# Batched cross-attention over 1601 keys, aligned second attention, and routed experts

A Trainium2 kernel in raw Bass, and a series of changes to it. Each change is traced through the code, then its result is given.

The eight batch items are handled as four pairs, with 64 queries per item, and each item attends to its own 1601 context rows, cut into 13 tiles of at most 128. PE transposes keys into `TR`, writes scores into `SC` and `ST`, and accumulates the weighted context in `ST`, while ACT and DVE move banks and compute the softmax with its maximum. A chain of steps per pair (`STEPS`) then does normalisation, a second attention whose gates and alignment share the buffer `res`, and expert routing; the chain of pair `p - 1` is interleaved with the scores and sums of pair `p`. Pair 0 is unrolled, pairs 1 and 2 run in a `Fori`, pair 3 is unrolled, and the last chains follow the list `ENDING`. Order between engines, and between most dependent operations of one engine (PE's accumulating matmuls follow program order), comes from named semaphores raised on completion and awaited by count.

## The inputs

The reference program's inputs, by name, type and shape:

~~~text
x: float32 [8, 64, 512]
ctx_1024: float32 [8, 1601, 512]
L0_xattn_Wq: float32 [512, 512]
L0_xattn_bq: float32 [512]
L0_xattn_Wk: float32 [512, 512]
L0_xattn_bk: float32 [512]
L0_xattn_Wv: float32 [512, 512]
L0_xattn_bv: float32 [512]
L0_attn_Wq: float32 [512, 512]
L0_attn_Wk: float32 [512, 512]
L0_attn_Wv: float32 [512, 512]
L0_attn_gq: float32 [32]
L0_attn_gk: float32 [32]
L0_attn_Wo: float32 [512, 512]
L0_attn_bo: float32 [512]
L0_attn_ln_w: float32 [512]
L0_attn_ln_b: float32 [512]
L0_ffn_gate_w: float32 [8, 512]
L0_ffn_w_gate: float32 [8, 256, 512]
L0_ffn_w_up: float32 [8, 256, 512]
L0_ffn_w_down: float32 [8, 512, 256]
~~~

## The kernel

This version passes the check below. Parts that the changes do not touch are left out, as marked.

~~~python
from contextlib import ExitStack
import concourse.bass as bass
from concourse import mybir
B, S, D = 8, 64, 512
KEYS = 1601
P = 128
DC = D // P
PAIRS = B // 2
FULL = KEYS // P
TAIL = KEYS - FULL * P
KT = FULL + 1
GT = 2
GROUPS = -(-KT // GT)
Q = 32
QUADS = P // Q
BLOCKS = GT * P // Q
SLOT_OF = {1: 0, 2: 1, 3: 2, 4: 0, 5: 1}
SPLIT_PARTS = ((1, 2), (3,), (4,), (5,))
EARLY = 2
TURN_FIRST = 6
CHUNKS = [(0, 4), (4, 8), (8, FULL), (FULL, KT)]
NCH = len(CHUNKS)
# ... lines 23 to 32 left out
    def tile(self, u):
        pos = u // GT + 1
        t = self.groups[pos] * GT + u % GT if pos < GROUPS else KT
        return t if t in self.tiles else None
    def split_at(self, u):
        pos = u // GT + 1
        return self.groups[pos] if u % GT == 0 and pos < GROUPS and self.groups[pos] in self.split else None
FIRST = Order((0, 4, 5, 6, 1, 2, 3), (1, 2, 3))
NEXT = Order((1, 2, 0, 3, 4, 5, 6), (1, 2, 3, 4, 5))
BIAS_AT = {8: (0, 2), 10: (2, 3), 12: (3, 4)}
HEADS, HD = 16, 32
HPC = P // HD
THRESH, SHARP = 0.29514, 15.0
EPS = 1e-5
NORM_EPS = 1e-12
E, I = 8, 256
IC = I // P
WIDE, NARROW = 64, 32
SLOTS = WIDE + NARROW
TILES = [[(P // WIDE * f + j, WIDE * j, WIDE) for j in range(P // WIDE)] for f in range(E * WIDE // P)]
TILES += [[(P // NARROW * f + j, NARROW * j, NARROW) for j in range(P // NARROW)] for f in range(E * NARROW // P)]
NT = len(TILES)
EROWS = 512
MAXR = -(-EROWS // SLOTS)
OWN = 2
NVEC = 4
ROWV = 2 * D + 2 * HD
STEPS = ("sum", "on", "y", "stats", "norm", "a2", "v", "q", "k", "kT", "turn", "align0", "align1", "bd", "gT", "col", "o",
         "hnorm", "h", "route", "rank")
BY_SCORES = {0: ("sum",), 1: ("on",), 2: ("y",), 3: ("stats",), 4: ("norm",), 5: ("a2",), 6: ("v", "q", "k"), 7: ("kT",),
             8: ("turn",), 9: ("align0",), 10: ("align1",), 11: ("bd", "gT"), 12: ("col",)}
BY_MAX = ("o",)
BY_SUMS = {1: ("hnorm", "h"), 2: ("route",), 3: ("rank",)}
LAST_SCORES = {0: ("sum",), 1: ("on",), 2: ("y",), 3: ("stats",), 4: ("norm",), 5: ("a2",), 6: ("v",), 8: ("q",)}
LAST_MAX = ("k",)
LAST_SUMS = {0: ("kT",), 2: ("turn",)}
_B, _L = PAIRS - 2, PAIRS - 1
ENDING = ((_L, "sum"), (_B, "align0"), (_L, "on"), (_B, "align1"), (_B, "bd"), (_L, "y"), (_L, "stats"), (_B, "gT"),
# ... lines 71 to 73 left out
FILL = {(_B, "col"): 10, (_L, "a2"): 4, (_L, "turn"): 4, (_L, "col"): 4, (_B, "h"): 6, (_B, "route"): 4, (_L, "h"): 4,
        (_L, "rank"): 4}
TOKEN_FILL = 25
NUM_MOVES = NCH // 2
AFTER = dict(zip(STEPS, STEPS[1:] + ("end",)))
LINKS = {"sum": 1, "stats": 2, "q": 1, "k": 1, "turn": 1, "o": 2, "route": 5, "rank": 2}
LINK_AT = {}
ATT_LINKS = 0
# ... lines 82 to 85 left out
SOFT_LINKS = NCH + 2
COUNT_LINKS = 3
ROUND_LINKS = 4 + NT
def program(nc, A):
    f32, f16, i32 = mybir.dt.float32, mybir.dt.float16, mybir.dt.int32
    ALU, ACT, AX = mybir.AluOpType, mybir.ActivationFunctionType, mybir.AxisListType
    scale = float(D) ** -0.5
    ctx = ExitStack()
    with ctx:
        def sb(name, shape, dt=f32):
            return ctx.enter_context(nc.sbuf_tensor(name + "_sb", shape, dt))
        def sem(name):
            return ctx.enter_context(nc.semaphore(name))
        CTX = sb("CTX", [P, 2 * KT * D])
        ctxb = CTX[:, :].rearrange("p (k t d) -> p k t d", k=2, t=KT)
        CT = sb("CT", [P, 2 * 2 * DC * GT * P])
        ctxT = CT[:, :].rearrange("p (a k c n) -> p a k c n", a=2, k=2, c=DC)
        iotaS = CT[:, 0:NT * P]
        PR = sb("PR", [P, KEYS + KT * P])
# ... lines 105 to 107 left out
        QK = sb("QK", [P, DC * B * S])
# ... lines 109 to 113 left out
        WV = sb("WV", [P, DC * D])
        wv = WV[:, :].rearrange("p (c n) -> p c n", c=DC)
        AW = sb("AW", [P, 3 * DC * D])
        awq, awk, awv = (AW[:, i * DC * D:(i + 1) * DC * D].rearrange("p (c n) -> p c n", c=DC) for i in range(3))
        AO = sb("AO", [P, DC * D])
        awo = AO[:, :].rearrange("p (c n) -> p c n", c=DC)
        WQK = sb("WQK", [P, 2 * DC * D])
# ... lines 121 to 124 left out
        XW = DC * 2 * I + IC * D
        FF = sb("FF", [P, OWN * XW])
# ... lines 127 to 136 left out
        wdn = [d.rearrange("p (c n) -> p c n", c=IC) for _, d in places]
        got = [AW[:, f * 2 * D:(f + 1) * 2 * D] for f in range(NT)]
        def tile(name):
            return sb(name, [P, D])
        qcur, qcurP = (sb(n, [P, DC, P]) for n in ("qcur", "qcurP"))
        xrow, x1_own, a2, sq, vs_own, qh, kh = (tile(n) for n in ("xrow", "x1", "a2", "sq", "vs", "qh", "kh"))
        rawT_own, normT_own = (sb(n, [P, DC, P]) for n in ("rawT", "normT"))
        x1_l, vs_l = (CT[:, NT * P + i * D:NT * P + (i + 1) * D] for i in range(2))
        rawT_l, normT_l = (CT[:, NT * P + i * D:NT * P + (i + 1) * D].rearrange("p (c n) -> p c n", c=DC) for i in range(2, 4))
        yout = [a2, kh]
        a2_l, sq_l, qh_l, kh_l = (QK[:, i * D:(i + 1) * D] for i in range(4))
        res = sb("res", [P, DC, HPC * S])
        qg, kg = (res[:, 2 * i:2 * i + 2, :].rearrange("p c (j d) -> p (c j) d", d=HD) for i in range(2))
        XR_own = sb("XR", [P, 2 * D])
        XR_l = CT[:, NT * P + 4 * D:NT * P + 6 * D]
        gwT = sb("gwT", [P, DC, E])
        vec = sb("vec", [P, NVEC, DC])
        rowv = sb("rowv", [P, ROWV])
        bv, bo = rowv[:, 0:D], rowv[:, D:2 * D]
        ident = sb("ident", [P, P])
        before = sb("before", [P, P], f16)
        ones16 = sb("ones16", [P, P], f16)
        token = sb("token", [P, PAIRS], f16)
        desc = sb("desc", [P, E])
        ebase = sb("ebase", [P, E])
# ... lines 162 to 188 left out
        def bank(name, n=1):
            return ctx.enter_context(nc.psum_tensor(name, [P, n * 512], f32))
        TR = [bank("TR0"), bank("TR1")]
        SC = bank("SC", 3)
        ST = bank("ST")
        AB = [bank("A0"), bank("A1")]
        def is_last(p):
            return isinstance(p, int) and p == PAIRS - 1
        def places_of(p):
            if is_last(p):
                return x1_l, vs_l, rawT_l, normT_l, XR_l, TR[0], TR[1]
            return x1_own, vs_own, rawT_own, normT_own, XR_own, AB[0], AB[1]
        def rows_of(p):
            return (a2_l, sq_l, qh_l, kh_l) if is_last(p) else (a2[:, :], sq[:, :], qh[:, :], kh[:, :])
        def gates_of(p):
            return rows_of(p)[3], rows_of(p)[2].rearrange("p (c n) -> p c n", c=DC)
        def v_bank(p):
            return SC[:, 0:D] if is_last(p) else places_of(p)[5][:, :]
        def gate_up(f):
            return AB[f % 2][:, 0:I], AB[f % 2][:, I:2 * I]
# ... lines 209 to 211 left out
        scratch = nc.dram_tensor("rows", (B * S, 2 * D), f32, kind="Internal").ap()
# ... lines 213 to 231 left out
        def earlier(eng, name, n):
            if not isinstance(n, int) or n > 0:
                eng.wait_ge(s[name], n)
        def earlier_last(eng, name, n):
            if isinstance(n, int) and n > 0:
                eng.wait_ge(s[name], n)
        def settle(eng):
            eng.sem_inc(s["passed"], 1)
        def turned_bank(bank):
            return bank[:, :].rearrange("p (c n) -> p c n", c=DC)
        def is_first(p):
            return isinstance(p, int) and p == 0
        def order_of(p):
            return FIRST if is_first(p) else NEXT
        def keys_moved(p, n):
            return n if is_first(p) else (len(NEXT.tiles) + NUM_MOVES) * p + (len(FIRST.tiles) - len(NEXT.tiles) + n)
        def numerators_moved(p, n):
            return keys_moved(p, len(order_of(p).tiles) + n)
        def split_turned(p, n):
            return 2 * n if is_first(p) else 2 * len(NEXT.split) * p + 2 * (len(FIRST.split) - len(NEXT.split) + n)
        def slot_free(eng, p, pos):
            earlier(eng, "scored", GROUPS * p + (pos - 1 if pos else 0))
        def move_keys(eng, copy, p, k, t):
            if t is None:
                return
# ... lines 257 to 259 left out
            slot_free(eng, p, pos)
            copy(ctxT[:, pos % 2, k, :, (t % GT) * P:(t % GT) * P + w], turned_bank(TR[k])[:, :, 0:w]).then_inc(s[f"moved{k}"], 1)
        def move_numerators(eng, copy, p, c):
            lo, hi = CHUNKS[c]
            w = P if c < NCH - 1 else TAIL
            eng.wait_ge(s[f"turned{c % 2}"], numerators_moved(p, c // 2 + 1))
            copy(probs[0:w, lo:hi, :], TR[c % 2][0:w, 0:(hi - lo) * P].rearrange("p (t q) -> p t q", q=P)).then_inc(s[f"moved{c % 2}"], 1)
        @block.sync
        def _(sp):
# ... lines 269 to 312 left out
            def load_weight(dst, name, signal):
                sp.dma_start(dst, A[name].rearrange("(c p) n -> p c n", p=P)).then_inc(s[signal], 16)
            def load_expert(e):
                sp.dma_start(wgu[e], A["wgu"][e]).then_inc(s_w[e], 16)
                sp.dma_start(wdn[e], A["wdn"][e]).then_inc(s_w[e], 16)
            def load_x(p):
                earlier(sp, "x1_made", p)
                sp.dma_start(xrow[:, :], A["x"][bass.ds(p * P, P), :]).then_inc(s["x_loaded"], 16)
            def store_rows(p):
                sp.wait_ge(s["xr_made"], p + 1)
                sp.dma_start(scratch[bass.ds(p * P, P), :], places_of(p)[4][:, :]).then_inc(s["xr_free"], 16)
# ... lines 324 to 341 left out
            sp.wait_ge(s["qk_made"], 2 * DC)
            sp.wait_ge(s["c_made"], 1)
            load_weight(awo, "awo", "awo_in")
            load_pair(1)
# ... lines 346 to 365 left out
        def _(pool):
            g = nc.gpsimd
            pool.dma_start(vec[:], A["vec"]).then_inc(s["vec_in"], 16)
            g.memset(nhalf[:], -0.5).then_inc(s["half_made"], 1)
            g.memset(ident[:], 0.0).then_inc(s["part_made"], 1)
# ... lines 371 to 384 left out
            g.iota(token[:], pattern=[[P, PAIRS]], base=1, channel_multiplier=1,
                   allow_small_or_imprecise_dtypes=True).then_inc(s["const_made"], 1)
            pool.dma_start(rowv[:], A["rowv"].partition_broadcast(P)).then_inc(s["rowv_in"], 16)
            pool.dma_start(gwT[:], A["gwT"]).then_inc(s["gwT_in"], 16)
            for i in range(2):
                pool.wait_ge(s["ln0_eps"], i + 1)
                g.tensor_tensor(rstd[:, 2 * i:2 * i + 2], rstd[:, 2 * i:2 * i + 2], nhalf[:, 0:2], ALU.pow).then_inc(s["ln0_pow"], 1)
            def pair_queries(p):
                pool.wait_ge(s["qk_moved"], DC if isinstance(p, int) and p == 0 else 2 * DC)
                earlier(pool, "scored", GROUPS * p)
                g.tensor_copy(qcur[:], qk[:, :, bass.ds(p * P, P)]).then_inc(s["qcur_made"], 1)
            def pair_bias(p):
                pool.wait_ge(s["c_moved"], 1)
                earlier(pool, "shift_made", p)
                g.tensor_copy(ccur[:], call[:, bass.ds(p, 1)]).then_inc(s["ccur_made"], 1)
            def add_bv(p):
                pool.wait_ge(s["x_loaded"], 16 * p + 16)
                g.tensor_tensor(xrow[:], xrow[:], bv, ALU.add).then_inc(s["xbv_made"], 1)
            def attention(p, step):
                x1, vs, rawT, normT, XR, A0, A1 = places_of(p)
                a2, sq, qh, kh = rows_of(p)
                gq, gqT = gates_of(p)
                if step == "norm":
                    pool.wait_ge(s["half_made"], 3)
                    pool.wait_ge(s["var1"], 3 * p + 3)
                    g.tensor_tensor(rstd[:, 0:3], rstd[:, 0:3], halves[:], ALU.pow).then_inc(s["pow1"], 1)
                elif step == "a2":
                    pool.wait_ge(s["a2_made"], p + 1)
                    g.tensor_tensor(x1[:, :], x1[:, :], bo, ALU.add).then_inc(s["x1b_made"], 1)
                elif step == "q":
                    pool.wait_ge(s["ssq"], p + 1)
                    g.tensor_tensor(rn[:, 0:HEADS], ss[:, 0:HEADS], nhalf[:, 0:HEADS], ALU.pow).then_inc(s["powq"], 1)
                elif step == "k":
                    earlier(pool, "resbd_made", 4 * p)
                    pool.wait_ge(s["qh_made"], p + 1)
                    g.tensor_tensor(qg, qh[:, :].rearrange("p (h d) -> p h d", h=HEADS),
                                    rowv[:, 2 * D:2 * D + HD].unsqueeze(1).to_broadcast([P, HEADS, HD]), ALU.mult).then_inc(s["qg_made"], 1)
                    pool.wait_ge(s["k_moved"], p + 1)
                    g.tensor_tensor(kg, kh[:, :].rearrange("p (h d) -> p h d", h=HEADS),
                                    rowv[:, 2 * D + HD:].unsqueeze(1).to_broadcast([P, HEADS, HD]), ALU.mult).then_inc(s["kg_made"], 1)
                    pool.wait_ge(s["ssk"], p + 1)
                    g.tensor_tensor(rn[:, HEADS:], ss[:, HEADS:], nhalf[:, HEADS:], ALU.pow).then_inc(s["powk"], 1)
                elif step == "turn":
                    pool.wait_ge(s["gates_made"], p + 1)
                    pool.wait_ge(s["v_moved"], p + 1)
                    v3 = vs[:, :].rearrange("p (h d) -> p h d", h=HEADS)
                    g.tensor_tensor(v3, v3, gates[:, HEADS:].unsqueeze(2).to_broadcast([P, HEADS, HD]), ALU.mult).then_inc(s["vp_made"], 1)
                elif step == "hnorm":
                    pool.wait_ge(s["var3"], p + 1)
                    g.tensor_tensor(rstd[:, 3:4], rstd[:, 3:4], nhalf[:, 0:1], ALU.pow).then_inc(s["pow3"], 1)
                elif step == "rank" and not is_last(p):
                    pool.wait_ge(s["rank_made"], p + 1)
                    g.tensor_tensor(onesum[:], onesum[:], onehot[:], ALU.add).then_inc(s["sum_hot"], 1)
            pair_queries(0)
            pair_bias(0)
# ... lines 440 to 482 left out
        def _(act):
            a = nc.scalar
            def move_x0(t):
                act.wait_ge(s["xnT_turned"], t + 1)
                a.copy(xnT[:, :, t * P:(t + 1) * P], turned_bank(TR[t % 2])).then_inc(s["xnT_made"], 1)
            act.wait_ge(s["bias_made"], 1)
            a.activation(primed[:], tbias[:], ACT.Exp)
            for half in range(2):
                if half == 0:
                    move_x0(0)
                    move_x0(1)
                    act.wait_ge(s["vec_in"], 16)
                for m in range(DC):
                    if half == 0 and m == DC - 1:
                        move_x0(2)
                        move_x0(3)
                    act.wait_ge(s["qp_made"], DC * half + m + 1)
                    a.activation(qpT[:, m, 2 * P * half:2 * P * (half + 1)], AB[m % 2][:, 0:2 * P], ACT.Identity,
                                 bias=vec[:, 0, m:m + 1]).then_inc(s["qp_moved"], 1)
            def move_qk(first, m):
                n = slice(0, P) if first else slice(P, PAIRS * P)
                act.wait_ge(s["qk_made"], (m if first else DC + m) + 1)
                a.copy(qk[:, m, n], AB[m % 2][:, n]).then_inc(s["qk_moved"], 1)
            for m in range(DC):
                move_qk(True, m)
            def next_queries(p, last, chunks=range(DC)):
                act.wait_ge(s["qk_moved"], 2 * DC)
                act.wait_ge(s["scored"], GROUPS * (p - 1) + last)
                for m in chunks:
                    for j in range(QUADS):
                        a.copy(qcurP[m * Q:(m + 1) * Q, j, :], qk[j * Q:(j + 1) * Q, m, bass.ds(p * P, P)]).then_inc(s["qcurP_made"], 1)
            def exponentials(p):
                act.wait_ge(s["shift_made"], p + 1)
# ... lines 516 to 520 left out
            def attention(p, step):
                x1, vs, rawT, normT, XR, A0, A1 = places_of(p)
                a2, sq, qh, kh = rows_of(p)
                gq, gqT = gates_of(p)
                if step == "sum":
                    act.wait_ge(s["rsum_made"], p + 1)
                    act.wait_ge(s["pv_chunk"], NCH * (p + 1))
                    a.activation(sq, ST[:, :], ACT.Identity, scale=esum[:, NCH + 1:NCH + 2]).then_inc(s["on_made"], 1)
                elif step == "on":
                    act.wait_ge(s["on_turned"], p + 1)
                    a.copy(rawT[:, :, :], turned_bank(A1)).then_inc(s["pvt_made"], 1)
                elif step == "a2":
                    act.wait_ge(s["a2_turned"], p + 1)
                    a.copy(rawT[:, :, :], turned_bank(A1)).then_inc(s["rawT_made"], 1)
                elif step == "v":
                    act.wait_ge(s["v_made"], p + 1)
                    act.wait_ge(s["ratio_made"], p + 1)
                    a.activation(vs[:, :], v_bank(p), ACT.Identity, scale=ratio[:, 0:1]).then_inc(s["v_moved"], 1)
                elif step == "q":
                    act.wait_ge(s["q_made"], p + 1)
                    a.activation(sq, A1[:, :], ACT.Square).then_inc(s["q_sq"], 1)
                elif step == "k":
                    act.wait_ge(s["k_made"], p + 1)
                    a.copy(kh, A0[:, :]).then_inc(s["k_moved"], 1)
                    act.wait_ge(s["ssq"], p + 1)
                    a.activation(sq, A0[:, :], ACT.Square).then_inc(s["k_sq"], 1)
                elif step == "kT":
                    act.wait_ge(s["k_turned"], p + 1)
                    a.copy(rawT[:, :, :], turned_bank(A0)).then_inc(s["kT_made"], 1)
                elif step == "turn":
                    act.wait_ge(s["q_turned"], p + 1)
                    for j in range(2):
                        q = slice(HD * j, HD * (j + 1))
                        a.copy(qmask[q, :, j, :], turned_bank(A1)[q, :, :]).then_inc(s["qmask_act"], 1)
                    act.wait_ge(s["gates_made"], p + 1)
                    a.copy(gq.rearrange("p (h d) -> p h d", h=HEADS),
                           gates[:, 0:HEADS].unsqueeze(2).to_broadcast([P, HEADS, HD])).then_inc(s["gq_made"], 1)
                elif step in ("align0", "align1"):
                    half = int(step[-1])
                    act.wait_ge(s["scaled_made"], 2 * p + half + 1)
                    a.activation(res[:, 2 * half:2 * half + 2, :], res[:, 2 * half:2 * half + 2, :], ACT.Tanh,
                                 scale=SHARP / 2, bias=tbias[:, 0:1]).then_inc(s["res_made"], 1)
                elif step == "gT":
                    act.wait_ge(s["gq_turned"], p + 1)
                    a.copy(gqT, turned_bank(A1)).then_inc(s["gqT_made"], 1)
                elif step == "h":
                    act.wait_ge(s["h_turned"], p + 1)
                    a.copy(normT[:, :, :], turned_bank(A1)).then_inc(s["hT_made"], 1)
                elif step == "route":
                    act.wait_ge(s["top_made"], p + 1)
                    a.activation(sm[:, 2:3], sm[:, 0:1], ACT.Exp, scale=-1.0).then_inc(s["en_made"], 1)
            for t in FIRST.tiles[:GT]:
                move_keys(act, a.copy, 0, 0, t)
            move_qk(False, 0)
            move_qk(False, 1)
            for t in FIRST.tiles[GT:]:
                move_keys(act, a.copy, 0, 0, t)
            act.wait_ge(s["c_made"], 1)
            a.copy(call[:], AB[1][:, 0:PAIRS]).then_inc(s["c_moved"], 1)
            exponentials(0)
            move_qk(False, 2)
# ... lines 582 to 585 left out
            def pair(p, by_scores, by_max, by_sums):
                for u in range(2 * GROUPS):
                    for step in by_scores.get(u, ()):
                        attention(p - 1, step)
                    move_keys(act, a.copy, p, 0, NEXT.tile(u))
# ... lines 591 to 608 left out
            with act.Fori(0, nr) as r:
                for f in range(NT):
# ... lines 611 to 614 left out
                    act.wait_ge(s["hact_turned"], NT * r + f + 1)
                    a.copy(hactT, hact_bank.rearrange("p (c n) -> p c n", c=IC)).then_inc(s["hactT_made"], 1)
        @block.vector
        def _(dve):
# ... lines 619 to 631 left out
            for i in range(2):
                dve.wait_ge(s[f"x_in{i}"], 16)
                for t in range(2 * i, 2 * i + 2):
                    link(v.bn_stats(st[:, t, :], xall[:, t, :]))
                    link(v.bn_aggr(mv[:, t, :], st[:, t, :]))
                v.tensor_scalar(rstd[:, 2 * i:2 * i + 2], mv[:, 2 * i:2 * i + 2, 1], EPS, None, ALU.add).then_inc(s["ln0_eps"], 1)
                dve.wait_ge(s["ln0_pow"], i + 1)
                for t in range(2 * i, 2 * i + 2):
                    v.tensor_scalar(xn[:, t, :], xall[:, t, :], mv[:, t, 0:1], rstd[:, t:t + 1], ALU.subtract, ALU.mult).then_inc(s["xn_made"], 1)
            def turn_split(p, grp):
                if grp is None:
# ... lines 643 to 650 left out
            def first_queries():
                for m in range(DC):
                    dve.wait_ge(s["qk_moved"], m + 1)
                    for j in range(QUADS):
                        v.tensor_copy(qcurP[m * Q:(m + 1) * Q, j, :], qk[j * Q:(j + 1) * Q, m, 0:P]).then_inc(s["qcurP_made"], 1)
            def maximum(p, c):
                o = order_of(p)
                link, _ = linker("soft_chain", SOFT_LINKS * p + o.maxima.index(c))
                dve.wait_ge(s["scored"], GROUPS * p + o.ready[c])
                link(v.tensor_reduce(mx[:, c:c + 1], chunk_scores[c], AX.X, ALU.max))
            def shift(p):
# ... lines 662 to 668 left out
                v.tensor_scalar(mx[:, NCH + 2:NCH + 3], mx[:, NCH + 1:NCH + 2], ccur[:, 0:1], -scale,
                                ALU.subtract, ALU.mult).then_inc(s["shift_made"], 1)
                assert n[0] + NCH == SOFT_LINKS
            def heads(x):
                return x.rearrange("p (h d) -> p h d", h=HEADS)
            links_made = [ATT_LINKS * (PAIRS - 2)]
            def attention(p, step):
# ... lines 676 to 678 left out
                def start(k):
                    return linker("att_chain", links_made[0] if isinstance(p, int) else ATT_LINKS * p + LINK_AT[k])
                def statistics(link, x, i):
                    link(v.bn_stats(st[:, i, :], x), settled=True)
                    link(v.bn_aggr(mv[:, i, :], st[:, i, :]))
# ... lines 684 to 688 left out
                elif step == "y":
                    dve.wait_ge(s["y_made"], p + 1)
                    dve.wait_ge(s["xbv_made"], p + 1)
                    v.tensor_tensor(x1[:, :], A0[:, :], xrow[:], ALU.add).then_inc(s["x1_made"], 1)
                elif step == "stats":
                    dve.wait_ge(s["x1_made"], p + 1)
                    statistics(link, x1[:, :], 0)
                    v.tensor_scalar(rstd[:, 0:1], mv[:, 0, 1:2], EPS, None, ALU.add).then_inc(s["var1"], 1)
                    for i in range(1, 3):
                        v.tensor_scalar(rstd[:, i:i + 1], mv[:, 0, 1:2], 1.0 + EPS, EPS * EPS, ALU.mult, ALU.add).then_inc(s["var1"], 1)
                elif step == "norm":
                    dve.wait_ge(s["pow1"], p + 1)
                    v.tensor_scalar(a2, x1[:, :], mv[:, 0, 0:1], rstd[:, 1:2], ALU.subtract, ALU.mult).then_inc(s["a2_made"], 1)
                    v.tensor_tensor(ratio[:], rstd[:, 0:1], rstd[:, 2:3], ALU.mult).then_inc(s["ratio_made"], 1)
                elif step == "a2":
                    dve.wait_ge(s["rawT_made"], p + 1)
                    for c in range(DC):
                        v.tensor_scalar(normT[:, c, :], rawT[:, c, :], vec[:, 2, c:c + 1], vec[:, 3, c:c + 1],
                                        ALU.mult, ALU.add).then_inc(s["normT_made"], 1)
                elif step == "q":
                    dve.wait_ge(s["q_sq"], p + 1)
                    link(v.tensor_reduce(ss[:, 0:HEADS], heads(sq), AX.X, ALU.add))
                    v.tensor_scalar(ss[:, 0:HEADS], ss[:, 0:HEADS], NORM_EPS ** 2, None, ALU.max).then_inc(s["ssq"], 1)
                elif step == "k":
                    dve.wait_ge(s["powq"], p + 1)
                    v.tensor_tensor(heads(qh), heads(A1[:, :]), rn[:, 0:HEADS].unsqueeze(2).to_broadcast([P, HEADS, HD]),
                                    ALU.mult).then_inc(s["qh_made"], 1)
                    dve.wait_ge(s["k_sq"], p + 1)
                    link(v.tensor_reduce(ss[:, HEADS:], heads(sq), AX.X, ALU.add))
                    v.tensor_scalar(ss[:, HEADS:], ss[:, HEADS:], NORM_EPS ** 2, None, ALU.max).then_inc(s["ssk"], 1)
                elif step == "turn":
                    dve.wait_ge(s["masks_zeroed"], 1)
                    dve.wait_ge(s["q_turned"], p + 1)
                    for j in range(2, HPC):
                        q = slice(HD * j, HD * (j + 1))
                        v.tensor_copy(qmask[q, :, j, :], turned_bank(A1)[q, :, :]).then_inc(s["qmask_dve"], 1)
                    dve.wait_ge(s["qg_made"], p + 1)
                    v.tensor_reduce(gates[:, 0:HEADS], qg, AX.X, ALU.add).then_inc(s["qg_sum"], 1)
                    dve.wait_ge(s["kg_made"], p + 1)
                    link(v.tensor_reduce(graw[:], kg, AX.X, ALU.add))
                    dve.wait_ge(s["powk"], p + 1)
                    dve.wait_ge(s["qg_sum"], p + 1)
                    v.tensor_tensor(gates[:, HEADS:], graw[:], rn[:, HEADS:], ALU.mult).then_inc(s["gates_made"], 1)
                elif step in ("align0", "align1"):
                    half = int(step[-1])
                    hs = HEADS // 2
                    dve.wait_ge(s["al_made"], 2 * p + half + 1)
                    v.tensor_tensor(res[:, 2 * half:2 * half + 2, :].rearrange("p c (j t) -> p (c j) t", t=S),
                                    (A0, A1)[half][:, :].rearrange("p (h t) -> p h t", t=S),
                                    rn[:, HEADS + hs * half:HEADS + hs * (half + 1)].unsqueeze(2).to_broadcast([P, hs, S]),
                                    ALU.mult).then_inc(s["scaled_made"], 1)
                elif step == "bd":
                    hs = HEADS // 2
                    for h in range(2):
                        dve.wait_ge(s["res_made"], 2 * p + h + 1)
                        for k in range(2):
                            q = slice(S * k, S * (k + 1))
                            v.tensor_scalar(resbd[q, hs * h:hs * (h + 1), q],
                                            res[q, 2 * h:2 * h + 2, :].rearrange("p c (j t) -> p (c j) t", t=S),
                                            1.0, 0.5, ALU.add, ALU.mult).then_inc(s["resbd_made"], 1)
                elif step == "col":
                    dve.wait_ge(s["col_made"], p + 1)
                    dve.wait_ge(s["gqT_made"], p + 1)
                    v.tensor_tensor(rawT[:, :, :], turned_bank(A0), gqT, ALU.mult).then_inc(s["cgT_made"], 1)
                elif step == "o":
                    dve.wait_ge(s["o_made"], p + 1)
                    dve.wait_ge(s["x1b_made"], p + 1)
                    if not is_last(p):
                        dve.wait_ge(s["xr_free"], 16 * p + 16)
                    v.tensor_tensor(XR[:, D:], A0[:, :], x1[:, :], ALU.add).then_inc(s["x2_made"], 1)
                    dve.wait_ge(s["x2_made"], p + 1)
                    statistics(link, XR[:, D:], 1)
                    v.tensor_scalar(rstd[:, 3:4], mv[:, 1, 1:2], EPS, None, ALU.add).then_inc(s["var3"], 1)
                elif step == "hnorm":
                    dve.wait_ge(s["pow3"], p + 1)
                    v.tensor_scalar(XR[:, 0:D], XR[:, D:], mv[:, 1, 0:1], rstd[:, 3:4], ALU.subtract, ALU.mult).then_inc(s["h_made"], 1)
                elif step == "route":
                    dve.wait_ge(s["lg_made"], p + 1)
                    v.tensor_reduce(sm[:, 0:1], A0[:, 0:E], AX.X, ALU.max).then_inc(s["top_made"], 1)
                    dve.wait_ge(s["top_made"], p + 1)
                    link(v.tensor_scalar(rt[:, 0, :], A0[:, 0:E], sm[:, 0:1], None, ALU.is_equal))
# ... lines 770 to 775 left out
                    dve.wait_ge(s["h_turned"], p + 1)
                    v.tensor_scalar(XR[:, 0:D], XR[:, 0:D], sm[:, 3:4], None, ALU.mult).then_inc(s["xr_made"], 1)
                elif step == "rank":
                    dve.wait_ge(s["rank_made"], p + 1)
                    link(v.tensor_tensor(rt[:, 1, :], A1[:, 0:E], ebase[:], ALU.add))
                    link(v.tensor_tensor(rt[:, 1, :], rt[:, 1, :], onehot[:], ALU.mult))
                    v.tensor_reduce(slot[:, bass.ds(p, 1)], rt[:, 1, :], AX.X, ALU.add).then_inc(s["slot_made"], 1)
                    if not is_last(p):
                        dve.wait_ge(s["sum_hot"], p + 1)
# ... lines 785 to 787 left out
            def choose(i):
                v.tensor_scalar(pick[:, i, :], iotaS, slot[:, i:i + 1], None, ALU.is_equal).then_inc(s["pick_made"], 1)
            dve.wait_ge(s["const_made"], 8)
            dve.wait_ge(s["vec_in"], 16)
            first_queries()
            for t in FIRST.tiles[:GT]:
                move_keys(dve, v.tensor_copy, 0, 1, t)
            for u in range(2 * GROUPS):
# ... lines 796 to 798 left out
                move_keys(dve, v.tensor_copy, 0, 1, FIRST.tile(u))
# ... lines 800 to 804 left out
            def pair(p, by_scores, by_max, by_sums):
                for u in range(2 * GROUPS):
# ... lines 807 to 814 left out
                    move_keys(dve, v.tensor_copy, p, 1, NEXT.tile(u))
# ... lines 816 to 846 left out
            link(v.tensor_reduce(cnt[:, 1:2], cnt[:, 2:2 + MAXR - 1], AX.X, ALU.add))
            v.tensor_scalar(rounds[0:1, 0:1], cnt[0:1, 1:2], 1.0, None, ALU.add).then_inc(s["rounds_made"], 1)
            assert n[0] == COUNT_LINKS
            dve.wait_ge(s["rounds_made"], 1)
            nr = dve.value_load(rounds[0:1, 0:1], min_val=1, max_val=MAXR)
            with dve.Fori(0, nr) as r:
                link, n = linker("round_chain", COUNT_LINKS + ROUND_LINKS * r)
                dve.wait_ge(s["tok_made"], r + 1)
                link(v.tensor_reduce(tok[:, 2, :], ST[:, 0:PAIRS * NT].rearrange("p (i f) -> p f i", i=PAIRS), AX.X, ALU.add))
                v.tensor_scalar(idxg[:], tok[:, 2, :], -1.0, 0.0, ALU.add, ALU.max).then_inc(s["idxg_made"], 1)
                link(v.tensor_scalar(tok[:, 0, :], tok[:, 2, :], 0.0, 2.0 * B * S, ALU.is_equal, ALU.mult))
                link(v.tensor_scalar(tok[:, 1, :], tok[:, 2, :], -1.0, None, ALU.add))
                v.tensor_tensor(idxs[:], tok[:, 0, :], tok[:, 1, :], ALU.add).then_inc(s["idxs_made"], 1)
                dve.wait_ge(s["pick_made"], PAIRS * r + PAIRS)
                link(v.tensor_scalar(slot[:], slot[:], float(-SLOTS), None, ALU.add))
                def move_x(f):
                    dve.wait_ge(s["x_turned"], NT * r + f + 1)
                    if f >= 2:
                        dve.wait_ge(s["gu_made"], NT * r + f - 1)
                    v.tensor_copy(xsT[:, f % 2, :, :], turned_bank(TR[f % 2])).then_inc(s["xT_moved"], 1)
                def finish(f):
                    dve.wait_ge(s["y2_made"], NT * r + f + 1)
                    if f >= 2:
                        dve.wait_ge(s_stored[f % 2], 16 * ((NT // 2) * r + f // 2))
                    v.tensor_tensor(yout[f % 2][:, :], down_bank[f % 2], got[f][:, D:], ALU.add).then_inc(s["yout_made"], 1)
                move_x(0)
                for f in range(NT):
# ... lines 874 to 890 left out
        def _(pe):
            t_ = nc.tensor
            pe.wait_ge(s["const_made"], 8)
            def turn_rows(bank, rows, n, w=P):
                for c in range(DC):
                    last = t_.transpose(bank[:, c * w:c * w + n], rows[:, c * P:(c + 1) * P], ident[0:n, 0:n])
                return last
# ... lines 898 to 903 left out
            def turn_x0(t):
                pe.wait_ge(s["xn_made"], t + 1)
                earlier(pe, "xnT_made", t - 1)
                turn_rows(TR[t % 2], xn[:, t, :], P).then_inc(s["xnT_turned"], 1)
# ... lines 908 to 922 left out
            def turn_keys(p, t):
                if t is None:
                    return
                o = order_of(p)
                w = P if t < FULL else TAIL
                for k in range(2):
                    for c, (lo, hi) in enumerate(CHUNKS):
                        if lo <= t < hi and t == min(i for i in o.tiles if i >= lo):
                            pe.wait_ge(s_ctx[k][c], 16 * p + 16)
                    earlier(pe, f"moved{k}", keys_moved(p, o.tiles.index(t)))
                    turn_rows(TR[k], ctxb[0:w, k, t, :], w, P).then_inc(s[f"turned{k}"], 1)
            def bring(first, m):
                n = slice(0, P) if first else slice(P, PAIRS * P)
                k = m if first else DC + m
                earlier(pe, "qk_moved", k - 1)
                for c in range(DC):
                    last = t_.matmul(AB[m % 2][:, n], wkT[:, c, m * P:(m + 1) * P], qpT[:, c, n], start=(c == 0), stop=(c == DC - 1))
                last.then_inc(s["qk_made"], 1)
            pe.wait_ge(s["wkT_in"], 16)
            pe.wait_ge(s["qp_moved"], 2 * DC)
            for m in range(DC):
                bring(True, m)
            def score(p, pos, half):
                o = order_of(p)
                grp = o.groups[pos]
                lo, n = grp * GT, GT * P if grp < GROUPS - 1 else TAIL
                split_group = grp in o.split
                if half == 0:
                    if split_group:
                        pe.wait_ge(s["keysT_made"], split_turned(p, o.split.index(grp) + 1))
                        if grp == o.split[0]:
                            pe.wait_ge(s["qcurP_made"], DC * QUADS * (p + 1))
                    else:
                        for k in range(2):
                            pe.wait_ge(s[f"moved{k}"], keys_moved(p, o.tiles.index(min(lo + GT, KT) - 1) + 1))
                        if lo == o.tiles[0]:
                            pe.wait_ge(s["qcur_made"], p + 1)
                    if pos == 0:
                        earlier(pe, "exp_made", NCH * p)
                    if grp == GROUPS - 1:
                        earlier(pe, "on_made", p)
                out = SC[:, lo * P:lo * P + n] if grp < GROUPS - 1 else ST[:, 0:n]
                for c in range(2 * half, 2 * half + 2):
                    for k in range(2):
                        q = slice(k * S, (k + 1) * S)
                        last = t_.matmul(out[q, :], (qcurP if split_group else qcur)[:, c, q], ctxT[:, pos % 2, k, c, 0:n], start=(c == 0), stop=(c == DC - 1))
                if half == 1:
                    last.then_inc(s["scored"], 1)
# ... lines 971 to 978 left out
            def weigh(p, c):
                lo, hi = CHUNKS[c]
                pe.wait_ge(s[f"moved{c % 2}"], numerators_moved(p, c // 2 + 1))
                if c == 0:
                    pe.wait_ge(s["exp_made"], NCH * (p + 1))
                for k in range(2):
                    pe.wait_ge(s_ctx[k][c], 16 * p + 16)
                for t in range(lo, hi):
                    w = P if t < FULL else TAIL
                    for k in range(2):
                        q = slice(k * S, (k + 1) * S)
                        last = t_.matmul(ST[q, :], probs[0:w, t, q], ctxb[0:w, k, t, :], start=(t == 0), stop=(t == KT - 1))
                last.then_inc(s["pv_chunk"], 1)
            def attention(p, step):
# ... lines 993 to 1021 left out
                elif step == "turn":
                    pe.wait_ge(s["qh_made"], p + 1)
                    turn_rows(A1, qh, P).then_inc(s["q_turned"], 1)
                elif step in ("align0", "align1"):
                    half = int(step[-1])
# ... lines 1027 to 1036 left out
                elif step == "gT":
                    pe.wait_ge(s["gq_made"], p + 1)
                    pe.wait_ge(s["scaled_made"], 2 * p + 2)
                    turn_rows(A1, gq, P).then_inc(s["gq_turned"], 1)
                elif step == "col":
                    pe.wait_ge(s["resbd_made"], 4 * p + 4)
# ... lines 1043 to 1057 left out
                    pe.wait_ge(s["gwT_in"], 16)
                    for c in range(DC):
                        last = t_.matmul(A0[:, 0:E], normT[:, c, :], gwT[:, c, :], start=(c == 0), stop=(c == DC - 1))
                    last.then_inc(s["lg_made"], 1)
                elif step == "rank":
                    pe.wait_ge(s["hot_made"], p + 1)
                    earlier_last(pe, "sum_hot", p)
                    t_.matmul(A1[:, 0:E], before[:], onehot[:], start=True, stop=False)
                    t_.matmul(A1[:, 0:E], ones16[:], onesum[:], start=False, stop=True).then_inc(s["rank_made"], 1)
                    if is_last(p):
                        t_.matmul(AB[1][:, 0:E], ones16[:], onesum[:], start=True, stop=False)
                        t_.matmul(AB[1][:, 0:E], ones16[:], onehot[:], start=False, stop=True).then_inc(s["count_made"], 1)
            def query_biases(m, n):
                if m == 0:
                    pe.wait_ge(s["qk_moved"], DC + 2)
                    pe.wait_ge(s["vec_in"], 16)
                for p in range(m, n):
                    for c in range(DC):
                        last = t_.matmul(AB[1][:, p:p + 1], qpT[:, c, p * P:(p + 1) * P], vec[:, 1, c:c + 1], start=(c == 0), stop=(c == DC - 1))
                if n == PAIRS:
                    last.then_inc(s["c_made"], 1)
            def scores(p, by_scores):
                o = order_of(p)
                if is_first(p):
                    for t in o.tiles[:GT]:
                        turn_keys(p, t)
                    bring(False, 0)
                    bring(False, 1)
                for u in range(2 * GROUPS):
                    for step in by_scores.get(u, ()):
                        attention(p - 1, step)
                    turn_keys(p, o.tile(u))
                    if is_first(p) and u in BIAS_AT:
                        query_biases(*BIAS_AT[u])
                    score(p, u // 2, u % 2)
            def sums(p, by_max, by_sums):
                for step in by_max:
                    attention(p - 1, step)
                turn_numerators(p, 0)
                for c in range(NCH):
                    if c + 1 < NCH:
                        turn_numerators(p, c + 1)
                    for step in by_sums.get(c, ()):
                        attention(p - 1, step)
                    weigh(p, c)
            scores(0, {})
            bring(False, 2)
            pe.wait_ge(s["c_moved"], 1)
            bring(False, 3)
            sums(0, (), {})
            with pe.Fori(1, PAIRS - 1) as p:
                scores(p, BY_SCORES)
                sums(p, BY_MAX, BY_SUMS)
            scores(PAIRS - 1, LAST_SCORES)
            sums(PAIRS - 1, LAST_MAX, LAST_SUMS)
            def find_tokens(r, i):
                pe.wait_ge(s["pick_made"], PAIRS * r + i + 1)
                for f in range(NT):
                    last = t_.matmul(ST[:, i * NT + f:i * NT + f + 1], pick[:, i, f * P:(f + 1) * P], token[:, i:i + 1],
                                     start=True, stop=True)
                if i == PAIRS - 1:
                    last.then_inc(s["tok_made"], 1)
            def keep_clock(n):
                for _ in range(n):
                    t_.matmul(SC[:, 2 * D:2 * D + P], ident[:], ident[:], start=True, stop=True)
# ... lines 1123 to 1134 left out
                def turn_x(f):
                    pe.wait_ge(s_got[f], 16 * r + 16)
                    if f >= 2:
                        pe.wait_ge(s["xT_moved"], NT * r + f - 1)
                    turn_rows(TR[f % 2], got[f], P).then_inc(s["x_turned"], 1)
# ... lines 1140 to 1180 left out
def kernel(**inputs):
# ... lines 1182 to 1185 left out
    def column(v):
        return v.reshape(DC, P).T
# ... lines 1188 to 1202 left out
    A = {k: nc.dram_tensor(k, v.shape, mybir.dt.from_np(v.dtype), kind="ExternalInput").ap() for k, v in arrays.items()}
    A["out"] = nc.dram_tensor("out", (B * S, D), mybir.dt.float32, kind="ExternalOutput").ap()
# ... lines 1205 to 1208 left out
~~~

## The check

Each version is built for the chip and then run in the instruction-level simulator with its race detector on. The run must end, and the outputs must be finite and agree with the reference within bounds. A version can fail by a data race (a PSUM bank conflict among them), a semaphore race, a deadlock, NaN or inf, wrong values, a read of memory that it has not written, or a refusal by the build. The simulator fills memory that was never written with NaN and refuses most reads of bytes that still belong to an earlier tile.

## Change 1, to the kernel above

~~~diff
--- before.py
+++ after.py
@@ -146,7 +146,7 @@
         yout = [a2, kh]
         a2_l, sq_l, qh_l, kh_l = (QK[:, i * D:(i + 1) * D] for i in range(4))
         res = sb("res", [P, DC, HPC * S])
-        qg, kg = (res[:, 2 * i:2 * i + 2, :].rearrange("p c (j d) -> p (c j) d", d=HD) for i in range(2))
+        kg, qg = (res[:, 2 * i:2 * i + 2, :].rearrange("p c (j d) -> p (c j) d", d=HD) for i in range(2))
         XR_own = sb("XR", [P, 2 * D])
         XR_l = CT[:, NT * P + 4 * D:NT * P + 6 * D]
         gwT = sb("gwT", [P, DC, E])
@@ -416,14 +416,14 @@
                     g.tensor_tensor(rn[:, 0:HEADS], ss[:, 0:HEADS], nhalf[:, 0:HEADS], ALU.pow).then_inc(s["powq"], 1)
                 elif step == "k":
                     earlier(pool, "resbd_made", 4 * p)
-                    pool.wait_ge(s["qh_made"], p + 1)
-                    g.tensor_tensor(qg, qh[:, :].rearrange("p (h d) -> p h d", h=HEADS),
-                                    rowv[:, 2 * D:2 * D + HD].unsqueeze(1).to_broadcast([P, HEADS, HD]), ALU.mult).then_inc(s["qg_made"], 1)
                     pool.wait_ge(s["k_moved"], p + 1)
                     g.tensor_tensor(kg, kh[:, :].rearrange("p (h d) -> p h d", h=HEADS),
                                     rowv[:, 2 * D + HD:].unsqueeze(1).to_broadcast([P, HEADS, HD]), ALU.mult).then_inc(s["kg_made"], 1)
                     pool.wait_ge(s["ssk"], p + 1)
                     g.tensor_tensor(rn[:, HEADS:], ss[:, HEADS:], nhalf[:, HEADS:], ALU.pow).then_inc(s["powk"], 1)
+                    pool.wait_ge(s["qh_made"], p + 1)
+                    g.tensor_tensor(qg, qh[:, :].rearrange("p (h d) -> p h d", h=HEADS),
+                                    rowv[:, 2 * D:2 * D + HD].unsqueeze(1).to_broadcast([P, HEADS, HD]), ALU.mult).then_inc(s["qg_made"], 1)
                 elif step == "turn":
                     pool.wait_ge(s["gates_made"], p + 1)
                     pool.wait_ge(s["v_moved"], p + 1)
@@ -552,14 +552,15 @@
                     for j in range(2):
                         q = slice(HD * j, HD * (j + 1))
                         a.copy(qmask[q, :, j, :], turned_bank(A1)[q, :, :]).then_inc(s["qmask_act"], 1)
-                    act.wait_ge(s["gates_made"], p + 1)
-                    a.copy(gq.rearrange("p (h d) -> p h d", h=HEADS),
-                           gates[:, 0:HEADS].unsqueeze(2).to_broadcast([P, HEADS, HD])).then_inc(s["gq_made"], 1)
                 elif step in ("align0", "align1"):
                     half = int(step[-1])
                     act.wait_ge(s["scaled_made"], 2 * p + half + 1)
                     a.activation(res[:, 2 * half:2 * half + 2, :], res[:, 2 * half:2 * half + 2, :], ACT.Tanh,
                                  scale=SHARP / 2, bias=tbias[:, 0:1]).then_inc(s["res_made"], 1)
+                    if half == 0:
+                        act.wait_ge(s["qg_sum"], p + 1)
+                        a.copy(gq.rearrange("p (h d) -> p h d", h=HEADS),
+                               gates[:, 0:HEADS].unsqueeze(2).to_broadcast([P, HEADS, HD])).then_inc(s["gq_made"], 1)
                 elif step == "gT":
                     act.wait_ge(s["gq_turned"], p + 1)
                     a.copy(gqT, turned_bank(A1)).then_inc(s["gqT_made"], 1)
@@ -722,12 +723,9 @@
                     for j in range(2, HPC):
                         q = slice(HD * j, HD * (j + 1))
                         v.tensor_copy(qmask[q, :, j, :], turned_bank(A1)[q, :, :]).then_inc(s["qmask_dve"], 1)
-                    dve.wait_ge(s["qg_made"], p + 1)
-                    v.tensor_reduce(gates[:, 0:HEADS], qg, AX.X, ALU.add).then_inc(s["qg_sum"], 1)
                     dve.wait_ge(s["kg_made"], p + 1)
                     link(v.tensor_reduce(graw[:], kg, AX.X, ALU.add))
                     dve.wait_ge(s["powk"], p + 1)
-                    dve.wait_ge(s["qg_sum"], p + 1)
                     v.tensor_tensor(gates[:, HEADS:], graw[:], rn[:, HEADS:], ALU.mult).then_inc(s["gates_made"], 1)
                 elif step in ("align0", "align1"):
                     half = int(step[-1])
@@ -737,6 +735,9 @@
                                     (A0, A1)[half][:, :].rearrange("p (h t) -> p h t", t=S),
                                     rn[:, HEADS + hs * half:HEADS + hs * (half + 1)].unsqueeze(2).to_broadcast([P, hs, S]),
                                     ALU.mult).then_inc(s["scaled_made"], 1)
+                    if half == 0:
+                        dve.wait_ge(s["qg_made"], p + 1)
+                        v.tensor_reduce(gates[:, 0:HEADS], qg, AX.X, ALU.add).then_inc(s["qg_sum"], 1)
                 elif step == "bd":
                     hs = HEADS // 2
                     for h in range(2):
~~~

The change swaps the halves of `res` holding `qg` and `kg`, has Pool make `kg` first, and moves `qg`'s reduction and ACT's `gq` copy from "turn" to "align0". Two things are to be checked: whether `qg`'s reduction is ordered before the "align1" scaling that overwrites its half of `res`, and whether `qg_sum` orders the `gq` copy after every read of `kh`.

With the swap `qg` is `res[:, 2:4, :]`, and DVE's "align1" scaling writes that half. The reduction reading `qg` now follows the "align0" scaling. `ENDING` lists `(_B, "align0")` and `(_B, "align1")` for pair 2. There the scaling waits only for `al_made` at 2 * 2 + 1 + 1 = 6, a count of PE's alignment products.

The reduction's signal, `qg_sum`, keeps one printed wait, ACT's in "align0". From there it reaches PE through `gq_made` in "gT", which `ENDING` lists after `(_B, "align1")`. The sixth `al_made` therefore does not carry the reduction. The Trainium skill's VectorE page says an op that is not held starts before the earlier one finishes, so sharing the DVE queue proves no completed read. The scaling's write to `res` races with the reduction's read.

`gq` lives in `kh`. DVE awaits `kg_made` in "turn" before issuing that reduction, so `qg_sum` implies Pool's read of `kh` is finished. ACT awaited `k_turned` in "kT" for PE's read. That place holds; `res` does not.

Verdict: it fails with a data race.

Result: the version failed with a data race.

~~~text
RaceCondition: Single-core race (core 0)
WRITE(res_sb) without proper synchronization with prior op READ(res_sb) which is DVE instruction #240, but this WRITE is only synchronized with DVE instructions through #238.
Prior Instruction I-1559 : DVE TensorReduce wait:S[qg_made]>=3 out=[dt.float32@gates_sb_set:[[32, 128], [1, 16]]] in=[dt.float32@res_sb_set+512:[[1024, 128], [32, 16], [1, 32]]] op=AluOpType.add axis=AxisListType.X  update:S[qg_sum]++1
Current Instruction I-1561 : DVE TensorTensor wait:S[al_made]>=6 out=[dt.float32@res_sb_set+512:[[1024, 128], [1, 512]]] in=[dt.float32@A1_set:[[512, 128], [1, 512]], dt.float32@rn_sb_set+24:[[32, 128], [1, 8], [0, 64]]] op=AluOpType.mult  update:S[scaled_made]++1
~~~

## Change 2, to the kernel above

~~~diff
--- before.py
+++ after.py
@@ -1067,15 +1067,6 @@
                     if is_last(p):
                         t_.matmul(AB[1][:, 0:E], ones16[:], onesum[:], start=True, stop=False)
                         t_.matmul(AB[1][:, 0:E], ones16[:], onehot[:], start=False, stop=True).then_inc(s["count_made"], 1)
-            def query_biases(m, n):
-                if m == 0:
-                    pe.wait_ge(s["qk_moved"], DC + 2)
-                    pe.wait_ge(s["vec_in"], 16)
-                for p in range(m, n):
-                    for c in range(DC):
-                        last = t_.matmul(AB[1][:, p:p + 1], qpT[:, c, p * P:(p + 1) * P], vec[:, 1, c:c + 1], start=(c == 0), stop=(c == DC - 1))
-                if n == PAIRS:
-                    last.then_inc(s["c_made"], 1)
             def scores(p, by_scores):
                 o = order_of(p)
                 if is_first(p):
@@ -1087,8 +1078,6 @@
                     for step in by_scores.get(u, ()):
                         attention(p - 1, step)
                     turn_keys(p, o.tile(u))
-                    if is_first(p) and u in BIAS_AT:
-                        query_biases(*BIAS_AT[u])
                     score(p, u // 2, u % 2)
             def sums(p, by_max, by_sums):
                 for step in by_max:
@@ -1101,6 +1090,12 @@
                         attention(p - 1, step)
                     weigh(p, c)
             scores(0, {})
+            pe.wait_ge(s["qk_moved"], DC + 2)
+            pe.wait_ge(s["vec_in"], 16)
+            for p in range(PAIRS):
+                for c in range(DC):
+                    last = t_.matmul(AB[1][:, p:p + 1], qpT[:, c, p * P:(p + 1) * P], vec[:, 1, c:c + 1], start=(c == 0), stop=(c == DC - 1))
+            last.then_inc(s["c_made"], 1)
             bring(False, 2)
             pe.wait_ge(s["c_moved"], 1)
             bring(False, 3)
~~~

The change removes `query_biases` from the loop in `scores` and issues all its matmuls together after `scores(0, {})`. Two things are to be checked: whether every wait inside `scores(0, {})` can be met before `c_made` and `c_moved` are raised, and whether `AB[1]` and `qpT` are free of other writes from `bring(False, 1)`'s move until `call` is copied.

ACT awaits `c_made` after moving `FIRST.tiles[GT:]`; behind that wait stand the `call` copy, `exponentials(0)` and `move_qk(False, 2)`. For pair 0 the `exp_made` and `on_made` counts are 0, so `earlier` emits no wait. SP awaits `c_made` behind `qk_made` at 8, and the eighth comes from `bring(False, 3)`, which already followed `scores(0, {})`. Pool runs `pair_queries(0)`, needing `qk_moved` at 4, ahead of `pair_bias(0)`, and DVE's `first_queries` needs the same four; its `shift`, which reads `ccur`, also needs every chunk's maximum and so follows the scores. The scores therefore finish without `c_made`.

`scores(0, {})` runs no attention step; apart from its two `bring` calls it writes `TR`, `SC` and `ST`. PE then awaits `qk_moved` at `DC + 2` = 6, and the sixth is `move_qk(False, 1)`, the read of `AB[1]`. Sixteen matmuls fill columns 0 to 3. By the skill's PSUM page a group's `start` clears bits, not data, so finished columns survive. `bring(False, 2)` writes `AB[0]`, and `bring(False, 3)` awaits `c_moved`. `qpT` was complete at `qp_moved` 8, and both late `bring` calls still read it. `AB[1]` stays intact until `call` is copied.

Verdict: it passes the check.

Result: the version passed the check.

## Change 3, on top of change 2

~~~diff
--- before.py
+++ after.py
@@ -146,7 +146,7 @@
         yout = [a2, kh]
         a2_l, sq_l, qh_l, kh_l = (QK[:, i * D:(i + 1) * D] for i in range(4))
         res = sb("res", [P, DC, HPC * S])
-        qg, kg = (res[:, 2 * i:2 * i + 2, :].rearrange("p c (j d) -> p (c j) d", d=HD) for i in range(2))
+        kg, qg = (res[:, 2 * i:2 * i + 2, :].rearrange("p c (j d) -> p (c j) d", d=HD) for i in range(2))
         XR_own = sb("XR", [P, 2 * D])
         XR_l = CT[:, NT * P + 4 * D:NT * P + 6 * D]
         gwT = sb("gwT", [P, DC, E])
@@ -416,14 +416,14 @@
                     g.tensor_tensor(rn[:, 0:HEADS], ss[:, 0:HEADS], nhalf[:, 0:HEADS], ALU.pow).then_inc(s["powq"], 1)
                 elif step == "k":
                     earlier(pool, "resbd_made", 4 * p)
-                    pool.wait_ge(s["qh_made"], p + 1)
-                    g.tensor_tensor(qg, qh[:, :].rearrange("p (h d) -> p h d", h=HEADS),
-                                    rowv[:, 2 * D:2 * D + HD].unsqueeze(1).to_broadcast([P, HEADS, HD]), ALU.mult).then_inc(s["qg_made"], 1)
                     pool.wait_ge(s["k_moved"], p + 1)
                     g.tensor_tensor(kg, kh[:, :].rearrange("p (h d) -> p h d", h=HEADS),
                                     rowv[:, 2 * D + HD:].unsqueeze(1).to_broadcast([P, HEADS, HD]), ALU.mult).then_inc(s["kg_made"], 1)
                     pool.wait_ge(s["ssk"], p + 1)
                     g.tensor_tensor(rn[:, HEADS:], ss[:, HEADS:], nhalf[:, HEADS:], ALU.pow).then_inc(s["powk"], 1)
+                    pool.wait_ge(s["qh_made"], p + 1)
+                    g.tensor_tensor(qg, qh[:, :].rearrange("p (h d) -> p h d", h=HEADS),
+                                    rowv[:, 2 * D:2 * D + HD].unsqueeze(1).to_broadcast([P, HEADS, HD]), ALU.mult).then_inc(s["qg_made"], 1)
                 elif step == "turn":
                     pool.wait_ge(s["gates_made"], p + 1)
                     pool.wait_ge(s["v_moved"], p + 1)
@@ -552,14 +552,15 @@
                     for j in range(2):
                         q = slice(HD * j, HD * (j + 1))
                         a.copy(qmask[q, :, j, :], turned_bank(A1)[q, :, :]).then_inc(s["qmask_act"], 1)
-                    act.wait_ge(s["gates_made"], p + 1)
-                    a.copy(gq.rearrange("p (h d) -> p h d", h=HEADS),
-                           gates[:, 0:HEADS].unsqueeze(2).to_broadcast([P, HEADS, HD])).then_inc(s["gq_made"], 1)
                 elif step in ("align0", "align1"):
                     half = int(step[-1])
                     act.wait_ge(s["scaled_made"], 2 * p + half + 1)
                     a.activation(res[:, 2 * half:2 * half + 2, :], res[:, 2 * half:2 * half + 2, :], ACT.Tanh,
                                  scale=SHARP / 2, bias=tbias[:, 0:1]).then_inc(s["res_made"], 1)
+                    if half == 0:
+                        act.wait_ge(s["qg_sum"], p + 1)
+                        a.copy(gq.rearrange("p (h d) -> p h d", h=HEADS),
+                               gates[:, 0:HEADS].unsqueeze(2).to_broadcast([P, HEADS, HD])).then_inc(s["gq_made"], 1)
                 elif step == "gT":
                     act.wait_ge(s["gq_turned"], p + 1)
                     a.copy(gqT, turned_bank(A1)).then_inc(s["gqT_made"], 1)
@@ -722,21 +723,23 @@
                     for j in range(2, HPC):
                         q = slice(HD * j, HD * (j + 1))
                         v.tensor_copy(qmask[q, :, j, :], turned_bank(A1)[q, :, :]).then_inc(s["qmask_dve"], 1)
-                    dve.wait_ge(s["qg_made"], p + 1)
-                    v.tensor_reduce(gates[:, 0:HEADS], qg, AX.X, ALU.add).then_inc(s["qg_sum"], 1)
                     dve.wait_ge(s["kg_made"], p + 1)
                     link(v.tensor_reduce(graw[:], kg, AX.X, ALU.add))
                     dve.wait_ge(s["powk"], p + 1)
-                    dve.wait_ge(s["qg_sum"], p + 1)
                     v.tensor_tensor(gates[:, HEADS:], graw[:], rn[:, HEADS:], ALU.mult).then_inc(s["gates_made"], 1)
                 elif step in ("align0", "align1"):
                     half = int(step[-1])
                     hs = HEADS // 2
                     dve.wait_ge(s["al_made"], 2 * p + half + 1)
+                    if half == 1:
+                        dve.wait_ge(s["qg_sum"], p + 1)
                     v.tensor_tensor(res[:, 2 * half:2 * half + 2, :].rearrange("p c (j t) -> p (c j) t", t=S),
                                     (A0, A1)[half][:, :].rearrange("p (h t) -> p h t", t=S),
                                     rn[:, HEADS + hs * half:HEADS + hs * (half + 1)].unsqueeze(2).to_broadcast([P, hs, S]),
                                     ALU.mult).then_inc(s["scaled_made"], 1)
+                    if half == 0:
+                        dve.wait_ge(s["qg_made"], p + 1)
+                        v.tensor_reduce(gates[:, 0:HEADS], qg, AX.X, ALU.add).then_inc(s["qg_sum"], 1)
                 elif step == "bd":
                     hs = HEADS // 2
                     for h in range(2):
~~~

The change swaps the halves of `res` for `qg` and `kg`, makes `kg` first, moves `qg`'s reduction and the `gq` copy to "align0", and waits on `qg_sum` before the "align1" scaling. Two things are to be checked: whether the "align1" scaling overwrites `qg` only after its reduction, and whether the `gq` copy, waiting on `qg_sum`, follows every read of `kh`.

`qg` now names `res[:, 2:4, :]`, 512 elements per partition, and `kg` the other half. Pool writes them once `resbd_made` has reached `4 * p`, when the previous pair's four "bd" reads are done. In "align0" the DVE scaling and ACT's Tanh touch no part of `res` but `res[:, 0:2, :]`. DVE then awaits `qg_made` at `p + 1` and reduces `qg`, adding one to `qg_sum`. The "align1" scaling awaits `qg_sum` at `p + 1`. Each pair adds one, so that count is this pair's completed reduction, and the reduction stands ahead on the same queue, so the wait can be met. The overwrite follows the read.

`gates_of` places `gq` in `kh`, which Pool's `kg` product reads and PE transposes. DVE awaits `kg_made` at `p + 1` in "turn", before it issues the `qg` reduction, so `qg_sum` at `p + 1` implies that product has completed. ACT itself awaited `k_turned` at `p + 1` in "kT", two steps earlier. The copy's input, `gates[:, 0:HEADS]`, is that reduction's output. The copy follows every read of `kh`.

Verdict: it passes the check.

Result: the version passed the check.

## Change 4, on top of change 3

~~~diff
--- before.py
+++ after.py
@@ -416,14 +416,14 @@
                     g.tensor_tensor(rn[:, 0:HEADS], ss[:, 0:HEADS], nhalf[:, 0:HEADS], ALU.pow).then_inc(s["powq"], 1)
                 elif step == "k":
                     earlier(pool, "resbd_made", 4 * p)
+                    pool.wait_ge(s["qh_made"], p + 1)
+                    g.tensor_tensor(qg, qh[:, :].rearrange("p (h d) -> p h d", h=HEADS),
+                                    rowv[:, 2 * D:2 * D + HD].unsqueeze(1).to_broadcast([P, HEADS, HD]), ALU.mult).then_inc(s["qg_made"], 1)
                     pool.wait_ge(s["k_moved"], p + 1)
                     g.tensor_tensor(kg, kh[:, :].rearrange("p (h d) -> p h d", h=HEADS),
                                     rowv[:, 2 * D + HD:].unsqueeze(1).to_broadcast([P, HEADS, HD]), ALU.mult).then_inc(s["kg_made"], 1)
                     pool.wait_ge(s["ssk"], p + 1)
                     g.tensor_tensor(rn[:, HEADS:], ss[:, HEADS:], nhalf[:, HEADS:], ALU.pow).then_inc(s["powk"], 1)
-                    pool.wait_ge(s["qh_made"], p + 1)
-                    g.tensor_tensor(qg, qh[:, :].rearrange("p (h d) -> p h d", h=HEADS),
-                                    rowv[:, 2 * D:2 * D + HD].unsqueeze(1).to_broadcast([P, HEADS, HD]), ALU.mult).then_inc(s["qg_made"], 1)
                 elif step == "turn":
                     pool.wait_ge(s["gates_made"], p + 1)
                     pool.wait_ge(s["v_moved"], p + 1)
@@ -1070,6 +1070,15 @@
                     if is_last(p):
                         t_.matmul(AB[1][:, 0:E], ones16[:], onesum[:], start=True, stop=False)
                         t_.matmul(AB[1][:, 0:E], ones16[:], onehot[:], start=False, stop=True).then_inc(s["count_made"], 1)
+            def query_biases(m, n):
+                if m == 0:
+                    pe.wait_ge(s["qk_moved"], DC + 2)
+                    pe.wait_ge(s["vec_in"], 16)
+                for p in range(m, n):
+                    for c in range(DC):
+                        last = t_.matmul(AB[1][:, p:p + 1], qpT[:, c, p * P:(p + 1) * P], vec[:, 1, c:c + 1], start=(c == 0), stop=(c == DC - 1))
+                if n == PAIRS:
+                    last.then_inc(s["c_made"], 1)
             def scores(p, by_scores):
                 o = order_of(p)
                 if is_first(p):
@@ -1081,6 +1090,8 @@
                     for step in by_scores.get(u, ()):
                         attention(p - 1, step)
                     turn_keys(p, o.tile(u))
+                    if is_first(p) and u in BIAS_AT:
+                        query_biases(*BIAS_AT[u])
                     score(p, u // 2, u % 2)
             def sums(p, by_max, by_sums):
                 for step in by_max:
@@ -1093,12 +1104,6 @@
                         attention(p - 1, step)
                     weigh(p, c)
             scores(0, {})
-            pe.wait_ge(s["qk_moved"], DC + 2)
-            pe.wait_ge(s["vec_in"], 16)
-            for p in range(PAIRS):
-                for c in range(DC):
-                    last = t_.matmul(AB[1][:, p:p + 1], qpT[:, c, p * P:(p + 1) * P], vec[:, 1, c:c + 1], start=(c == 0), stop=(c == DC - 1))
-            last.then_inc(s["c_made"], 1)
             bring(False, 2)
             pe.wait_ge(s["c_moved"], 1)
             bring(False, 3)
~~~

The change makes Pool build `qg` before `kg` again, with the swapped halves of `res` kept, and returns `query_biases` to the loop in `scores`. Two things are to be checked: whether `qg`'s half of `res` stays untouched from Pool's write until the reduction after "align0", and whether `AB[1]` is free when `query_biases` first writes it and stays so until `c_moved`.

`qg` keeps `res[:, 2:4, :]`. Pool first awaits `resbd_made` at `4 * p`, four "bd" reads for each earlier pair, then writes `qg`, then writes `kg` into `res[:, 0:2, :]`. The "align0" scaling and Tanh write that lower half too. The other writers of the upper half are the "align1" scaling and the Tanh after it. The scaling awaits `qg_sum` at `p + 1`, raised once per pair when the reduction completes; the Tanh awaits `scaled_made` at `2 * p + 2`, behind the scaling. The reduction itself awaits `qg_made`. From Pool's write to that read nothing else stores there.

`query_biases` first writes `AB[1]` at `u` = 8, after `qk_moved` reaches `DC + 2` = 6. ACT raises four in `move_qk(True, m)` and two in `move_qk(False, 0)` and `move_qk(False, 1)`, all ahead of its `c_made` wait, and the sixth has read `AB[1]`. Columns 0 and 1, then 2, then 3 follow at `u` = 8, 10 and 12. Between them `scores(0, {})` writes only `SC`. `bring(False, 2)` takes `AB[0]`, and `bring(False, 3)` awaits `c_moved`. The bank stays free of other writes.

Verdict: it passes the check.

Result: the version passed the check.

## Change 5, to the kernel above

~~~diff
--- before.py
+++ after.py
@@ -146,7 +146,7 @@
         yout = [a2, kh]
         a2_l, sq_l, qh_l, kh_l = (QK[:, i * D:(i + 1) * D] for i in range(4))
         res = sb("res", [P, DC, HPC * S])
-        qg, kg = (res[:, 2 * i:2 * i + 2, :].rearrange("p c (j d) -> p (c j) d", d=HD) for i in range(2))
+        kg, qg = (res[:, 2 * i:2 * i + 2, :].rearrange("p c (j d) -> p (c j) d", d=HD) for i in range(2))
         XR_own = sb("XR", [P, 2 * D])
         XR_l = CT[:, NT * P + 4 * D:NT * P + 6 * D]
         gwT = sb("gwT", [P, DC, E])
@@ -416,14 +416,14 @@
                     g.tensor_tensor(rn[:, 0:HEADS], ss[:, 0:HEADS], nhalf[:, 0:HEADS], ALU.pow).then_inc(s["powq"], 1)
                 elif step == "k":
                     earlier(pool, "resbd_made", 4 * p)
-                    pool.wait_ge(s["qh_made"], p + 1)
-                    g.tensor_tensor(qg, qh[:, :].rearrange("p (h d) -> p h d", h=HEADS),
-                                    rowv[:, 2 * D:2 * D + HD].unsqueeze(1).to_broadcast([P, HEADS, HD]), ALU.mult).then_inc(s["qg_made"], 1)
                     pool.wait_ge(s["k_moved"], p + 1)
                     g.tensor_tensor(kg, kh[:, :].rearrange("p (h d) -> p h d", h=HEADS),
                                     rowv[:, 2 * D + HD:].unsqueeze(1).to_broadcast([P, HEADS, HD]), ALU.mult).then_inc(s["kg_made"], 1)
                     pool.wait_ge(s["ssk"], p + 1)
                     g.tensor_tensor(rn[:, HEADS:], ss[:, HEADS:], nhalf[:, HEADS:], ALU.pow).then_inc(s["powk"], 1)
+                    pool.wait_ge(s["qh_made"], p + 1)
+                    g.tensor_tensor(qg, qh[:, :].rearrange("p (h d) -> p h d", h=HEADS),
+                                    rowv[:, 2 * D:2 * D + HD].unsqueeze(1).to_broadcast([P, HEADS, HD]), ALU.mult).then_inc(s["qg_made"], 1)
                 elif step == "turn":
                     pool.wait_ge(s["gates_made"], p + 1)
                     pool.wait_ge(s["v_moved"], p + 1)
@@ -552,14 +552,15 @@
                     for j in range(2):
                         q = slice(HD * j, HD * (j + 1))
                         a.copy(qmask[q, :, j, :], turned_bank(A1)[q, :, :]).then_inc(s["qmask_act"], 1)
-                    act.wait_ge(s["gates_made"], p + 1)
-                    a.copy(gq.rearrange("p (h d) -> p h d", h=HEADS),
-                           gates[:, 0:HEADS].unsqueeze(2).to_broadcast([P, HEADS, HD])).then_inc(s["gq_made"], 1)
                 elif step in ("align0", "align1"):
                     half = int(step[-1])
                     act.wait_ge(s["scaled_made"], 2 * p + half + 1)
                     a.activation(res[:, 2 * half:2 * half + 2, :], res[:, 2 * half:2 * half + 2, :], ACT.Tanh,
                                  scale=SHARP / 2, bias=tbias[:, 0:1]).then_inc(s["res_made"], 1)
+                    if half == 0:
+                        act.wait_ge(s["qg_sum"], p + 1)
+                        a.copy(gq.rearrange("p (h d) -> p h d", h=HEADS),
+                               gates[:, 0:HEADS].unsqueeze(2).to_broadcast([P, HEADS, HD])).then_inc(s["gq_made"], 1)
                 elif step == "gT":
                     act.wait_ge(s["gq_turned"], p + 1)
                     a.copy(gqT, turned_bank(A1)).then_inc(s["gqT_made"], 1)
@@ -722,21 +723,23 @@
                     for j in range(2, HPC):
                         q = slice(HD * j, HD * (j + 1))
                         v.tensor_copy(qmask[q, :, j, :], turned_bank(A1)[q, :, :]).then_inc(s["qmask_dve"], 1)
-                    dve.wait_ge(s["qg_made"], p + 1)
-                    v.tensor_reduce(gates[:, 0:HEADS], qg, AX.X, ALU.add).then_inc(s["qg_sum"], 1)
                     dve.wait_ge(s["kg_made"], p + 1)
                     link(v.tensor_reduce(graw[:], kg, AX.X, ALU.add))
                     dve.wait_ge(s["powk"], p + 1)
-                    dve.wait_ge(s["qg_sum"], p + 1)
                     v.tensor_tensor(gates[:, HEADS:], graw[:], rn[:, HEADS:], ALU.mult).then_inc(s["gates_made"], 1)
                 elif step in ("align0", "align1"):
                     half = int(step[-1])
                     hs = HEADS // 2
                     dve.wait_ge(s["al_made"], 2 * p + half + 1)
+                    if half == 1:
+                        dve.wait_ge(s["qg_sum"], p + 1)
                     v.tensor_tensor(res[:, 2 * half:2 * half + 2, :].rearrange("p c (j t) -> p (c j) t", t=S),
                                     (A0, A1)[half][:, :].rearrange("p (h t) -> p h t", t=S),
                                     rn[:, HEADS + hs * half:HEADS + hs * (half + 1)].unsqueeze(2).to_broadcast([P, hs, S]),
                                     ALU.mult).then_inc(s["scaled_made"], 1)
+                    if half == 0:
+                        dve.wait_ge(s["qg_made"], p + 1)
+                        v.tensor_reduce(gates[:, 0:HEADS], qg, AX.X, ALU.add).then_inc(s["qg_sum"], 1)
                 elif step == "bd":
                     hs = HEADS // 2
                     for h in range(2):
~~~

The change swaps `qg` and `kg` in `res`, makes `kg` first, moves `qg`'s reduction and the `gq` copy into "align0", and adds a `qg_sum` wait to "align1". Two things are to be checked: whether `qg`'s reduction completes before the "align1" scaling overwrites its half, and whether `qg_sum`, replacing `gates_made`, orders the `gq` copy after Pool's and PE's reads of `kh`.

The reduction of `qg` reads `res[:, 2:4, :]`, and the "align1" scaling writes the same 512 elements per partition. Both are DVE instructions, the reduction issued at the end of "align0". Between them stands `dve.wait_ge(s["qg_sum"], p + 1)`. The reduction is the one instruction that raises `qg_sum`, once per pair: pair 0 brings it to 1, pair 2 to 3, pair 3 to 4. The wait for pair `p` thus cannot pass on an earlier pair's count, and the increment comes with the instruction's completion. The read is finished before the scaling starts.

`gq` is the `kh` row buffer. Pool reads it in the `kg` product, and the skill's GPSIMD page says a Pool instruction completes when reads and writes are done on all eight cores. DVE awaits that product's `kg_made` at `p + 1` in "turn" and issues the `qg` reduction later, so `qg_sum` at `p + 1` carries it. PE's read is behind `k_turned`, which ACT awaited in "kT" before reaching "align0". `gates[:, 0:HEADS]` is written by the reduction itself. Replacing `gates_made` leaves the copy after both reads.

Verdict: it passes the check.

Result: the version passed the check.
